# A change to a kernel

A Trainium2 kernel in raw Bass. Each change is traced through the code before it is run; then its result is given, and at the end why.

## The inputs

From the reference program:

~~~python
kernel_name = 'mk_gnn_resnorm_d2_gnn_r8_e57a64'
~~~

The reference program's inputs, by name, type and shape:

~~~text
x: float32 [12500, 64]
src: int32 [400000]
dst: int32 [400000]
L0_gnn_W1: float32 [128, 64]
L0_gnn_b1: float32 [64]
L0_gnn_W2: float32 [64, 64]
L0_gnn_b2: float32 [64]
L1_gnn_W: float32 [64, 256]
L1_gnn_att_src: float32 [1, 4, 64]
L1_gnn_att_dst: float32 [1, 4, 64]
L1_gnn_bias: float32 [64]
~~~

## The kernel

This version passes the check below. Parts that the changes do not touch are left out, as marked.

~~~python
import concourse.bass as bass
from concourse import mybir
from contextlib import ExitStack
N, E, D, H = 12500, 400000, 64, 4
P = 128
NB = -(-N // P)
LAST = N - (NB - 1) * P
TG = 8
GE = TG * P
GS = 8
TS = TG * GS
NT = E // P
NG = -(-E // GE)
NS = -(-NG // GS)
G = NS * GS
T = G * TG
EP = T * P
XW = D + 1 + H
UW = H * (D + 1)
YW = UW + H + 1
BIG = 2.0 ** 100
STEPS = G + NB - 1
AHEAD = 2 * GS - 1
PAST = AHEAD + 1
BF = 3 * D
PADNODE = 1000000
NC = -(-NT // P)
RL = NT - (NC - 1) * P
NU = -(-NC // 4)
NCH = 7
BC = NB // NCH
PAIRS = NB // 2
LENT = (TS - 1, 0)
LOAD = 8
FOURS = -(-NB // 4)
XCUT = [0, 32, 64, NB]
QCUT = [0, 32, 64, 80, NB]
EPS = 1e-5
def build(nc, x, src, dst, W1, b1, W2, b2, W, att_src, att_dst, bias, out, q_dram, x_dram, srcT_dram,
          dstT_dram, flag_dram):
    f32, i32, bf16 = mybir.dt.float32, mybir.dt.int32, mybir.dt.bfloat16
    ALU, ACT, AX = mybir.AluOpType, mybir.ActivationFunctionType, mybir.AxisListType
    ds = bass.ds
    ctx = ExitStack()
    with ctx:
        def sb(name, shape, dt=f32):
            return ctx.enter_context(nc.sbuf_tensor(name, shape, dt))
        def sem(name):
            return ctx.enter_context(nc.semaphore(name))
        state = sb("state", [P, NB * UW])
        big = sb("big", [P, 2 * TS * XW + NB * XW])
        x1 = big[:, 2 * TS * XW:].rearrange("p (b d) -> p b d", d=XW)
        Mx = x1[:, :, D + 1:XW]
        S = sb("S", [P, 5 * TG, P], bf16)
        ST = sb("ST", [P, TG, P], bf16)
        Y = sb("Y", [P, TG, YW])
        rowD = sb("rowD", [P, GE], i32)
        rowX = sb("rowX", [P, GE + 1])
        rowR = rowX[0:32, :]
        rowA = sb("rowA", [P, GE])
        rowF = rowA[0:32, :]
        idx = sb("idx", [P, 2, TS], i32)
        dstc = sb("dstc", [P, 2, TS])
        edgeM = sb("edgeM", [P, 2 * TS, H])
        edgeE = sb("edgeE", [P, 2 * TS, H + 1])
        edgeA = sb("edgeA", [P, TG, 32])
        ident = sb("ident", [P, P])
        identb = sb("identb", [P, P], bf16)
        iotaf = rowX[:, 0:P]
        blk = sb("blk", [P, NB])
        Bt = sb("Bt", [1, AHEAD + G + 2], i32)
        adst = sb("adst", [P, NB, H])
        adp = sb("adp", [P, NB, 3, H], bf16)
        adx = sb("adx", [P, TG, H])
        zz = sb("zz", [P, 2, TG, H])
        lz = sb("lz", [P, 2, TG, H])
        dw = sb("dw", [P, TG, H])
        few = sb("few", [P, 8 * H + 2 + TG // 2])
        nz = few[:, 0:3 * H].rearrange("p (a h) -> p a h", h=H)
        mnew = few[:, 3 * H:4 * H]
        dd = few[:, 4 * H:6 * H].rearrange("p (a h) -> p a h", h=H)
        ee = few[:, 6 * H:8 * H].rearrange("p (a h) -> p a h", h=H)
        warm = few[:, 8 * H:8 * H + 2]
        rel = few[:, 8 * H + 2:8 * H + 2 + TG // 2].bitcast(bf16)
        Tm = sb("Tm", [P, H, D + 1])
        usum = Tm[:, 0, 0:D]
        wsb = rowA[:, 0:H * D]
        attb = rowA[:, H * D:3 * H * D].rearrange("p (a c) -> p a c", a=2)
        w1 = rowA[0:D + 1, 3 * H * D:3 * H * D + 2 * D]
        va2 = rowA[:, 3 * H * D + 2 * D:3 * H * D + 2 * D + 4 * H]
        mv = edgeA[:, :, :].rearrange("p j c -> p (j c)")
        mean, var = mv[:, 0:NB], mv[:, NB:2 * NB]
        max_flat = edgeM[:, :, :].rearrange("p t h -> p (t h)")
        edge_flat = edgeE[:, :, :].rearrange("p t h -> p (t h)")
        b2q = max_flat[0:3, 2 * P:2 * P + TG * D // 2].bitcast(bf16)
        wf = max_flat[:, 0:2 * D].rearrange("p (a d) -> p a d", a=2)
        biasb = edge_flat[:, 400:400 + D]
        w2d = edge_flat[:, 2 * D + 2:4 * D + 2]
        onesb = edge_flat[0:3, 4 * D + 2:4 * D + 2 + P // 2].bitcast(bf16)
        Yf = Y[:, :, :].rearrange("p t d -> p (t d)")
        b2r = Yf[0:1, 0:2 * TG * D].rearrange("p (a c) -> p a c", a=2)
        b2p = Yf[0:1, 2 * TG * D:2 * TG * D + 3 * TG * D // 2].bitcast(bf16).rearrange("p (k c) -> p k c", k=3)
        pu = ctx.enter_context(nc.psum_tensor("pu", [P, 2 * 512], f32))
        ps = [ctx.enter_context(nc.psum_tensor(f"ps{i}", [P, 512], f32)) for i in range(6)]
        ps += [pu[:, 0:512], pu[:, 512:1024]]
        iotas = [ps[3][:, 0:P], ps[5][:, 0:P]]
        wb = ps[1][:, 0:TG * H].rearrange("p (t h) -> p t h", h=H)
        x0 = state[:, 0:NB * D].rearrange("p (b d) -> p b d", d=D)
        pq = state[:, NB * D:4 * NB * D].bitcast(bf16).rearrange("p (x b k d) -> p x b k d", x=2, k=3, d=D)
        acc = state[:, :].rearrange("p (b h d) -> p b h d", h=H, d=D + 1)
        g0 = big[:, 0:TS * BF].bitcast(bf16).rearrange("p (t k d) -> p t k d", k=3, d=D)
        g0r = big[:, 0:TS * BF].bitcast(bf16).rearrange("p (t d) -> p t d", d=BF)
        g1 = big[:, 0:2 * TS * XW].rearrange("p (t d) -> p t d", d=XW)
        h1 = Yf[:, 0:TG * D].rearrange("p (t d) -> p t d", d=D)
        az1 = Yf[:, TG * D:2 * TG * D].rearrange("p (t d) -> p t d", d=D)
        az2 = Yf[:, 2 * TG * D:3 * TG * D]
        h2 = ps[1][:, :]
        h2p = rowX[:, 0:3 * TG * D // 2].bitcast(bf16).rearrange("p (k c) -> p k c", k=3)
        h1T = rowA[:, 0:4 * P].rearrange("p (t e) -> p t e", e=P)
        Sf = S[:, 3 * TG:5 * TG, :].rearrange("p t n -> p (t n)").bitcast(f32).rearrange("p (t n) -> p t n", n=P)
        FLAGS = E // P
        edges = big[:, 2 * TS * (BF // 2):2 * TS * (BF // 2) + FLAGS + 1]
        rows_i = big[:, 0:NC * P].bitcast(i32)
        rows_f = big[:, NC * P:2 * NC * P]
        srcT = big[:, 2 * NC * P:2 * NC * P + T].bitcast(i32)
        dstT = big[:, 2 * NC * P + T:2 * NC * P + 2 * T]
# ... lines 127 to 144 left out
        LAGS = [{"rel": 0, "S": 0, "stp": 0, "sts": 0, "z0": 0, "z1": 0, "az0": 0,
                 "az1": 0, "h0": 1, "h1": 1, "htp": 1, "hts": 1, "z2": 1, "az2": 1,
                 "h2": 2, "hi": 2, "rest": 2, "mid": 2, "lo": 3, "U": 3, "us": 4, "acc": 4},
                {"rel": 0, "S": 0, "stp": 0, "sts": 1, "ad": 1, "adx": 2, "zz": 2,
                 "lz": 2, "dw": 2, "w": 2, "sf0": 2, "sf1": 3, "y0": 3, "y1": 3, "U0": 3, "U1": 3, "nz": 4,
                 "nl": 4, "np": 4, "mnew": 4, "dd": 4, "e": 4, "mb": 4, "tm": 4, "old": 5, "acc": 5}]
        L = [{n: sem(f"l{l}_{n}") for n in LAGS[l]} for l in range(2)]
        class Turn:
            def __init__(self, eng, l, sn, r=0, b=0, tail=-1):
                self.eng, self.l, self.sn, self.r, self.b, self.tail = eng, l, sn, r, b, tail
                self.values = {}
            def has(self, lag):
                return lag > self.tail
            def after(self, stage, back):
                if back not in self.values:
                    value = self.sn + (PAST + 1 - back)
                    self.values[back] = value if isinstance(value, int) else self.eng.snap(value)
                self.eng.wait_ge(L[self.l][stage], self.values[back])
        class Past:
            def __init__(self, eng, name, n, top):
                self.eng, self.top = eng, top
                self.regs = [eng.alloc_register(f"{name}{j}") for j in range(n)]
                for x in self.regs:
                    eng.reg_mov(x, 0)
            def back(self, n):
                return self.eng.snap(self.regs[n - 1], min_val=0, max_val=self.top)
            def push(self, value):
                for a, b in zip(self.regs[::-1], self.regs[-2::-1]):
                    self.eng.reg_mov(a, b)
                self.eng.reg_mov(self.regs[0], value)
        def tails(eng, l, turn):
            for k in range(max(LAGS[l].values())):
                turn(Turn(eng, l, STEPS + k, tail=k))
        def prime(eng, l, names):
            for n in names.split():
                eng.sem_inc(L[l][n], PAST - LAGS[l][n])
# ... lines 181 to 196 left out
        def supers(eng, body):
            with eng.Fori(0, NS // 2) as q:
                body(q * 2, q, 0)
                body(q * 2 + 1, q, 1)
            if NS % 2:
                body(NS - 1, NS // 2, 0)
        def apart(eng):
            eng.sem_inc(idle, 1)
        class Walk:
            def __init__(self, eng, name):
                self.eng = eng
                self.first, self.last, self.ahead = [eng.alloc_register(f"{name}_{x}") for x in ("first", "last", "ahead")]
                eng.reg_mov(self.first, 0)
                eng.reg_mov(self.last, self.block(AHEAD + 1))
                eng.reg_mov(self.ahead, 0)
            def block(self, at):
                return self.eng.value_load(Bt[0:1, ds(at, 1)], min_val=0, max_val=NB - 1)
# ... lines 214 to 227 left out
            def steps(self, l, i, turn, arrive=None, between=None):
                apart(self.eng)
                with self.eng.Fori(0, GS if between is None else GS - 1) as r:
                    self.group(l, i, r, turn, arrive)
                if between is not None:
                    between()
                    apart(self.eng)
                    self.group(l, i, GS - 1, turn, arrive)
        @block.sync
        def _(sp):
# ... lines 238 to 249 left out
            for h in range(2):
                sp.dma_start(wsb[h * D:(h + 1) * D, :], W[:, :]).then_inc(s["load"], 16)
            sp.dma_start(biasb[:, :], bias.rearrange("(a d) -> a d", a=1).to_broadcast([P, D])).then_inc(s["load"], 16)
            sp.dma_start(attb[:, 0, :], att_src.rearrange("a h d -> a (h d)").to_broadcast([P, H * D])
                         ).then_inc(s["load"], 16)
            sp.dma_start(attb[:, 1, :], att_dst.rearrange("a h d -> a (h d)").to_broadcast([P, H * D])
                         ).then_inc(s["load"], 16)
            def q_chunk(k):
                sp.wait_ge(tab0["v"], -(-QCUT[k + 1] // 4))
                sp.dma_start(q_dram.rearrange("(b p) d -> p b d", p=P)[:, QCUT[k]:QCUT[k + 1], :],
                             pq[:, 1, QCUT[k]:QCUT[k + 1], :, :].rearrange("p b k d -> p b (k d)")
                             ).then_inc(s["q_out"], 16)
# ... lines 262 to 280 left out
            def chunk(l, i, half):
                sp.wait_ge(gdone, i + (l * NS + 1))
                sp.dma_start(idx[:, half, :], srcT_dram[:, ds(i * TS, TS)]).then_inc(idx_in[half], 16)
                sp.wait_ge(fredge_flatd, i + (l * NS + 1))
                sp.dma_start(dstc[:, half, :], dstT_dram[:, ds(i * TS, TS)]).then_inc(dst_in[half], 16)
            numbers = [rowD[32:33, k * P:(k + 1) * P] for k in range(2)]
            picked = [sp.alloc_register(f"row{j}") for j in range(LOAD)]
            def row_numbers(l, i, half):
                sp.dma_start(numbers[half], src[ds(i * GE * GS + LENT[l] * P, P)].rearrange("(a e) -> a e", a=1)
                             ).then_inc(row_no[half], 16)
            def buffer_free(l, i):
                r = LENT[l] // TG
                gone = sp.value_load(Bt[0:1, ds(i * GS + r, 1)], min_val=0, max_val=NB - 1)
                sp.wait_ge(L[l]["y1" if l else "z1"], sp.snap(i * GS + gone + (r + PAST - AHEAD)))
            def fetch_rows(l, half, lo, hi):
                for a in range(lo, hi, LOAD):
                    sp.reg_load(picked, numbers[half][:, a:a + LOAD])
                    for j in range(LOAD):
                        row = sp.snap(picked[j], min_val=0, max_val=N - 1)
                        o = (g1 if l else g0r)[a + j:a + j + 1, half * TS + LENT[l], :]
                        sp.dma_start(o, (x_dram if l else q_dram)[ds(row, 1), :]).then_inc(rows_here[l][half][j % 2], 16)
            ROWCUT = [min(P, LOAD * -(-P * r // (LOAD * (GS - 1)))) for r in range(GS)]
# ... lines 303 to 390 left out
                    def steps_before(r):
                        gone = pool.value_load(Bt[0:1, ds(i * GS + r, 1)], min_val=0, max_val=NB - 1)
                        return pool.snap(i * GS + gone + (r + PAST - AHEAD))
# ... lines 394 to 410 left out
        def _(dve):
            v = nc.vector
            count = [0]
            def link(ins):
                count[0] += 1
                ins.then_inc(vch, 1)
                dve.wait_ge(vch, count[0])
# ... lines 418 to 438 left out
            def rows(k):
                dve.wait_ge(s["rows_in"], 32 * (k + 1))
                if k:
                    dve.wait_ge(s["rt"], NU)
                link(v.tensor_copy(rows_f[:, 0:(NC - 1) * P], rows_i[:, 0:(NC - 1) * P]))
                v.tensor_copy(rows_f[0:RL, (NC - 1) * P:NC * P],
                              rows_i[0:RL, (NC - 1) * P:NC * P]).then_inc(s["rf"], 1)
# ... lines 446 to 459 left out
            def four(ap, n):
                return ap[:, 0:n * P].rearrange("p (b x d) -> p x b d", x=2, d=D)
# ... lines 462 to 480 left out
            def hv(ap, h):
                return ap[:, h * 4:(h + 1) * 4, :]
            def places(k, half):
                k.after("S", 1)
                v.tensor_scalar(rel[:, :], dstc[:, half, ds(k.r * TG, TG)], blk[:, ds(k.b, 1)], None,
                                ALU.subtract).then_inc(L[k.l]["rel"], 1)
            def onehot(k, buf):
                k.after("rel", 0)
                v.tensor_tensor(S[:, ds(buf, TG), :], iotas[k.l][:, :].unsqueeze(1).to_broadcast([P, TG, P]),
                                rel[:, :].unsqueeze(2).to_broadcast([P, TG, P]),
                                ALU.is_equal).then_inc(L[k.l]["S"], 1)
            blocks = Past(dve, "block", 4, NB - 1)
            def turn0(half):
                m = L[0]
                def turn(k):
                    if k.has(4):
                        k.after("U", 4)
                        k.after("acc", 5)
                        v.tensor_reduce(usum[:, :], ps[6][:, 0:BF].rearrange("p (k d) -> p d k", k=3),
                                        AX.X, ALU.add).then_inc(m["us"], 1)
                    if k.has(3):
                        k.after("mid", 3)
                        v.tensor_tensor(h2p[:, 2, :], h2, h2p[:, 1, :], ALU.subtract).then_inc(m["lo"], 1)
                    if k.has(0):
                        places(k, half)
                        onehot(k, (k.sn % 4) * TG)
                        k.peek()
                    elif k.has(3):
                        k.after("lo", 3)
                    if k.has(4):
                        b = blocks.back(4 - max(k.tail, 0))
                        k.after("us", 4)
                        v.tensor_tensor(x0[:, ds(b, 1), :], x0[:, ds(b, 1), :], usum[:, :].unsqueeze(1),
                                        ALU.add).then_inc(m["acc"], 1)
                    if k.has(1):
                        for h in range(2):
                            k.after(f"az{h}", 1)
                            v.tensor_tensor(hv(h1, h), ps[4 + h][:, 0:256].rearrange("p (t d) -> p t d", d=D),
                                            hv(az1, h), ALU.max).then_inc(m[f"h{h}"], 1)
                    if k.has(2):
                        k.after("az2", 2)
                        k.after("lo", 3)
                        v.tensor_tensor(h2, ps[7][:, :], az2, ALU.max).then_inc(m["h2"], 1)
                        k.after("hi", 2)
                        v.tensor_tensor(h2, h2, h2p[:, 0, :], ALU.subtract).then_inc(m["rest"], 1)
                    if k.has(0):
                        blocks.push(k.b)
                return turn
            walk0 = Walk(dve, "walk0")
            def steps0(i, q, half):
                dve.wait_ge(dst_in[half], (q + 1) * 16)
                walk0.steps(0, i, turn0(half))
                dve.sem_inc(fredge_flatd, 1)
# ... lines 534 to 546 left out
            link(v.tensor_tensor(edges[:, 0:FLAGS], whole[:, 1:FLAGS + 1], whole[:, 0:FLAGS], ALU.not_equal))
            v.tensor_scalar(edges[:, 0:FLAGS], edges[:, 0:FLAGS], -BIG, None, ALU.mult).then_inc(s["flag"], 1)
            supers(dve, steps0)
            tails(dve, 0, turn0(0))
            dve.wait_ge(L[0]["acc"], STEPS + PAST)
            prime(dve, 1, "y1")
            dve.wait_ge(s["flag_out"], 32)
            link(v.memset(x1[:, :, D:D + 1], 1.0))
            def chunk_of(ap, c):
                return ap[:, c * BC:(c + 1) * BC]
            def centre(y, c, base):
                mm = mean[:, c * BC:(c + 1) * BC]
                link(v.tensor_reduce(mm, y, AX.X, ALU.add))
                link(v.tensor_scalar(mm, mm, 1.0 / D, None, ALU.mult))
                v.tensor_tensor(y, y, mm.unsqueeze(2).to_broadcast([P, BC, D]), ALU.subtract).then_inc(centred, 1)
            def spreads(c, base):
                vv = var[:, c * BC:(c + 1) * BC]
                dve.wait_ge(squared, base + c + 1)
                link(v.tensor_reduce(vv, ln_t[c % 2], AX.X, ALU.add))
                v.tensor_scalar(vv, vv, 1.0 / D, EPS, ALU.mult, ALU.add).then_inc(spread, 1)
            def scale(y, c, base):
                vv = var[:, c * BC:(c + 1) * BC]
                dve.wait_ge(rooted, base + c + 1)
                link(v.reciprocal(vv, vv))
                v.tensor_tensor(y, y, vv.unsqueeze(2).to_broadcast([P, BC, D]), ALU.mult).then_inc(normed, 1)
            def logits(c):
                dve.wait_ge(tab1["m"], c + 1)
                po = ps[6 + c % 2][:, 0:BC * 2 * H].rearrange("p (b e) -> p b e", e=2 * H)
                v.tensor_copy(adst[:, c * BC:(c + 1) * BC, :], po[:, :, H:2 * H])
                v.tensor_copy(x1[:, c * BC:(c + 1) * BC, D + 1:XW], po[:, :, 0:H]).then_inc(tab1["v"], 1)
            centre(chunk_of(x0, 0), 0, 0)
            for c in range(NCH):
# ... lines 579 to 581 left out
                if c:
                    logits(c - 1)
                scale(chunk_of(x0, c), c, 0)
            logits(NCH - 1)
            dve.wait_ge(tab1["v"], NCH)
# ... lines 587 to 592 left out
            for h in range(H):
                link(v.tensor_copy(acc[:, :, h, :], x1[:, :, 0:D + 1]))
            dve.wait_ge(x_out, 16 * NCH)
            link(v.tensor_tensor(Mx[:, :, :], Mx[:, :, :], adst[:, :, :], ALU.add))
            link(v.scalar_tensor_tensor(Mx[:, :, :], Mx[:, :, :], 0.2, Mx[:, :, :], ALU.mult, ALU.max))
            link(v.tensor_tensor(x1[:, :, 0:D], x1[:, :, 0:D], biasb.unsqueeze(1).to_broadcast([P, NB, D]), ALU.add))
            link(v.memset(S[:, :, :], 0.0))
            link(v.tensor_copy(iotas[1][:, :], iotas[0][:, :]))
            link(v.memset(rowR[:, 0:1], -BIG))
            link(v.memset(rowR[:, GE:GE + 1], -BIG))
            link(v.memset(ps[0][:, :], 0.0))
            link(v.memset(ps[2][:, :], 0.0))
            link(v.memset(ps[6][:, :], 0.0))
            link(v.memset(ps[7][:, :], 0.0))
            link(v.memset(Y[:, :, :], 0.0))
            link(v.memset(mnew[:, :], 0.0))
            link(v.memset(warm[:, :], 0.0))
            link(v.memset(wb[:, :, :], 0.0))
            link(v.memset(Tm[:, :, :], 0.0))
            link(v.memset(ee[:, :, :], 1.0))
            dve.sem_inc(sgv, 1)
            prime(dve, 1, "rel S adx zz lz dw y0 nz nl np mnew dd old acc")
            dve.sem_inc(clean, 1)
            def arrived(i, q, half):
                dve.wait_ge(gath[half], q * (16 * (TS - 1)) + 16 * (TS - 1))
                for a in range(2):
                    dve.wait_ge(rows_here[1][half][a], q * (8 * P) + 8 * P)
                dve.sem_inc(gdone, 1)
                gt = g1[:, half * TS:(half + 1) * TS, D + 1:XW].rearrange("p (g j) h -> p j h g", j=TG)
                v.tensor_copy(edgeA[:, :, :].rearrange("p j (h g) -> p j h g", h=H), gt).then_inc(sgv, 1)
                dve.wait_ge(row_in, i * (16 * H) + 16 * H)
                v.tensor_scalar(rowF[0:GS, :], rowR[0:GS, 1:GE + 1], -1.0, None, ALU.is_lt).then_inc(sgv, 1)
            def maxima(i, half):
                def lk(n, ins):
                    ins.then_inc(dvs, 1)
                    dve.wait_ge(dvs, i * 4 + n)
                dve.wait_ge(sgp, i * 2 + 1)
                pf = [ps[3][0:32, :], ps[4][0:32, :]]
                for h in range(2):
                    lk(1 + h, v.tensor_tensor_scan(pf[h], rowR[:, h * 512:h * 512 + 512], pf[h],
                                                   -BIG if h == 0 else pf[0][:, 511:512], ALU.add, ALU.max))
                rowM = rowD[0:32, :].bitcast(f32)
                for h in (1, 0):
                    a = v.tensor_tensor_scan(rowM[:, h * 512:h * 512 + 512][:, ::-1],
                                             rowR[:, h * 512 + 1:h * 512 + 513][:, ::-1], pf[h][:, ::-1],
                                             -BIG if h == 1 else rowM[:, 512:513], ALU.add, ALU.max)
                    a.then_inc(sgv, 1)
                    if h:
# ... lines 641 to 645 left out
                v.tensor_copy(edgeM[:, own, :].rearrange("p (g j) h -> p j h g", j=TG), pm).then_inc(dvs, 1)
                v.tensor_scalar(edgeE[:, own, H].rearrange("p (g j) -> p j g", j=TG), fl, BIG, None, ALU.mult)
                dve.wait_ge(dvs, i * 4 + 3)
                lk(4, v.tensor_tensor(edgeE[:, own, 0:H].rearrange("p (g j) h -> p j h g", j=TG),
                                      edgeM[:, own, :].rearrange("p (g j) h -> p j h g", j=TG), fl.unsqueeze(2).to_broadcast([P, TG, H, GS]), ALU.mult))
                dve.sem_inc(sgv, 1)
            tiles = Past(dve, "tile", 3, 2 * TS - TG)
            blocks1 = Past(dve, "blk", 5, NB - 1)
            def weigh(k, h, at):
                k.after(f"U{h}", 4)
                rows = slice(h * 4, h * 4 + 4)
                v.tensor_tensor(Y[:, rows, 0:UW].rearrange("p t (h d) -> p t h d", h=H),
                                g1[:, ds(at + h * 4, 4), 0:D + 1].unsqueeze(2).to_broadcast([P, 4, H, D + 1]),
                                wb[:, rows, :].unsqueeze(3).to_broadcast([P, 4, H, D + 1]),
                                ALU.mult).then_inc(L[1][f"y{h}"], 1)
            def turn1(half):
                m = L[1]
                def turn(k):
                    t = max(k.tail, 0)
                    if k.has(3):
                        at = tiles.back(3 - t)
                        k.after("w", 3)
                        weigh(k, 0, at)
                    if k.has(0):
                        k.peek()
                    if k.has(5):
                        ab = acc[:, ds(blocks1.back(5 - t), 1), :, :].rearrange("p b h d -> p (b h) d")
                        k.after("e", 5)
                        v.tensor_tensor(ab, ab, ee[:, 0, :].unsqueeze(2).to_broadcast([P, H, D + 1]), ALU.mult
                                        ).then_inc(m["old"], 1)
                    if k.has(3):
                        weigh(k, 1, at)
                    if k.has(5):
                        k.after("old", 5)
                        k.after("tm", 5)
                        v.tensor_tensor(ab, ab, Tm[:, :, :], ALU.add).then_inc(m["acc"], 1)
                    if k.has(2):
                        here = tiles.back(2 - t)
                        zf = zz[:, :, :, :].rearrange("p a t h -> p (a t h)")
                        k.after("ad", 2)
                        v.tensor_reduce(adx[:, :, :],
                                        ps[2][:, 0:TG * 3 * H].rearrange("p (t k h) -> p t h k", k=3, h=H),
                                        AX.X, ALU.add).then_inc(m["adx"], 1)
                    if k.has(4):
                        b = blocks1.back(4 - t)
                        mb = Mx[:, ds(b, 1), :]
                        ends = pu[:, ds((k.sn % 2) * 512, YW)]
                        k.after("U1", 4)
                        v.tensor_tensor(nz[:, 0:1, :], ends[:, UW:UW + H].unsqueeze(1), adst[:, ds(b, 1), :],
                                        ALU.add).then_inc(m["nz"], 1)
                    if k.has(2):
                        k.after("adx", 2)
                        v.tensor_tensor(zz[:, 0], g1[:, ds(here, TG), D + 1:XW], adx[:, :, :], ALU.add)
                        v.tensor_tensor(zz[:, 1], edgeM[:, ds(here, TG), :], adx[:, :, :], ALU.add
                                        ).then_inc(m["zz"], 1)
                    if k.has(4):
                        k.after("nz", 4)
                        v.scalar_tensor_tensor(nz[:, 1, :], nz[:, 0, :], 0.2, nz[:, 0, :], ALU.mult, ALU.max
                                               ).then_inc(m["nl"], 1)
                    if k.has(2):
                        k.after("zz", 2)
                        v.scalar_tensor_tensor(lz[:, :, :, :].rearrange("p a t h -> p (a t h)"), zf, 0.2, zf,
                                               ALU.mult, ALU.max).then_inc(m["lz"], 1)
                    if k.has(4):
                        k.after("nl", 4)
                        v.scalar_tensor_tensor(nz[:, 2, :], ends[:, UW + H:YW].to_broadcast([P, H]), -BIG,
                                               nz[:, 1, :], ALU.add, ALU.add).then_inc(m["np"], 1)
                    if k.has(2):
                        k.after("lz", 2)
                        v.tensor_tensor(dw[:, :, :], lz[:, 0], lz[:, 1], ALU.subtract).then_inc(m["dw"], 1)
                    if k.has(4):
                        k.after("np", 4)
                        v.tensor_tensor(mnew[:, :].unsqueeze(1), nz[:, 2:3, :], mb, ALU.max
                                        ).then_inc(m["mnew"], 1)
                    if k.has(0):
                        places(k, half)
                    if k.has(4):
                        k.after("mnew", 4)
                        v.tensor_tensor(dd[:, 0:1, :], mb, mnew[:, :].unsqueeze(1), ALU.subtract)
                        v.tensor_tensor(dd[:, 1, :], nz[:, 2, :], mnew[:, :], ALU.subtract).then_inc(m["dd"], 1)
                    if k.has(0):
                        k.after("sf1", 3)
                        onehot(k, (k.sn % 3) * TG)
                        tiles.push(k.r * TG + half * TS)
                        blocks1.push(k.b)
                return turn
            walk1 = Walk(dve, "walk1")
            def steps1(i, q, half):
                maxima(i, half)
                dve.wait_ge(dst_in[half], (q + 1 + (NS - NS // 2 if half == 0 else NS // 2)) * 16)
                last = isinstance(i, int) and i == NS - 1
                walk1.steps(1, i, turn1(half), between=None if last else lambda: arrived(i + 1, q + half, 1 - half))
                dve.sem_inc(fredge_flatd, 1)
            arrived(0, 0, 0)
            supers(dve, steps1)
            tails(dve, 1, turn1(0))
            dve.wait_ge(L[1]["acc"], STEPS + PAST)
            link(v.tensor_scalar(Mx[:, :, :], acc[:, :, :, D], 1e-16, None, ALU.add))
            link(v.reciprocal(Mx[:, :, :], Mx[:, :, :]))
            link(v.tensor_scalar(Mx[:, :, :], Mx[:, :, :], 1.0 / H, None, ALU.mult))
            def heads(j):
                if j >= 4:
                    dve.wait_ge(fin["tp"], j - 3)
                v.tensor_tensor(o2[j % 4].rearrange("p (b h d) -> p b h d", b=2, h=H), acc[:, j * 2:j * 2 + 2, :, 0:D],
                                Mx[:, j * 2:j * 2 + 2, :].unsqueeze(3).to_broadcast([P, 2, H, D]), ALU.mult
                                ).then_inc(fin["st"], 1)
            def residual(g):
                n = min(8, NB - g * 8)
                dve.wait_ge(fin["m"], g * 4 + n // 2)
                v.tensor_tensor(x1[:, g * 8:g * 8 + n, 0:D], x1[:, g * 8:g * 8 + n, 0:D],
                                ps[6 + g % 2][:, 0:n * D].rearrange("p (b d) -> p b d", d=D), ALU.add
                                ).then_inc(fin["v"], 1)
# ... lines 758 to 773 left out
        def _(pe):
            t_ = nc.tensor
            pe.wait_ge(s["idn"], 2)
            def index_rows(k, q):
                pe.wait_ge(s["rf"], k + 1)
                u = k * NU + q
                if u >= 2:
                    pe.wait_ge(s["rc"], u - 1)
                for c in range(q * 4, min(q * 4 + 4, NC)):
                    n = P if c < NC - 1 else RL
                    last = t_.transpose(ps[u % 2][:, c % 4 * P:c % 4 * P + n], rows_f[0:n, c * P:c * P + P],
                                        ident[0:n, 0:n])
                last.then_inc(s["rt"], 1)
# ... lines 787 to 811 left out
            def transposes(k, buf):
                k.after("S", 0)
                k.after("sts", 1)
                hot = S[:, ds(buf, TG), :]
                o = ps[0][:, :].bitcast(bf16)
                for t in range(TG):
                    last = t_.transpose(o[:, t * P:t * P + P], hot[:, t, :], identb[:, :])
                last.then_inc(L[k.l]["stp"], 1)
            def turn0(half):
                m = L[0]
                def turn(k):
                    if k.has(3):
                        buf = ((k.sn + 1) % 4) * TG
                        hot = S[:, ds(buf, TG), :]
                        k.after("lo", 3)
                        k.after("us", 4)
                        for t in range(TG):
                            last = t_.matmul(ps[6][:, 0:BF].rearrange("p (k d) -> p k d", k=3), hot[:, t, :],
                                             h2p[:, :, t * D:t * D + D], start=(t == 0), stop=(t == TG - 1))
                        last.then_inc(m["U"], 1)
                    if k.has(0):
                        transposes(k, (k.sn % 4) * TG)
                    if k.has(1):
                        k.after("hts", 2)
                        for h in range(2):
                            k.after(f"h{h}", 1)
                            for j in range(2):
                                last = t_.transpose(ps[2][:, (h * 2 + j) * P:(h * 2 + j) * P + P],
                                                    h1[:, h * 4 + 2 * j:h * 4 + 2 * j + 2, :]
                                                    .rearrange("p t d -> p (t d)"), ident[:, :])
                        last.then_inc(m["htp"], 1)
                    if k.has(0):
                        k.after("sts", 0)
                        for h in range(2):
                            for j in range(3):
                                t_.matmul(ps[4 + h][:, 0:256], identb[:, :],
                                          g0[:, ds(k.r * TG + (half * TS + 4 * h), 4), j, :], start=(j == 0),
                                          stop=False, skip_group_check=True)
                            for t in range(4):
                                for j in range(3):
                                    last = t_.matmul(ps[4 + h][:, t * D:t * D + D], ST[:, h * 4 + t, :],
                                                     pq[:, 0, ds(k.b, 1), j, :], start=False,
                                                     stop=(t == 3 and j == 2), skip_group_check=True)
                            last.then_inc(m[f"z{h}"], 1)
                        k.peek()
                    if k.has(1):
                        k.after("h2", 2)
                        t_.matmul(ps[7][:, :], onesb[:, :], b2q[:, :], start=True, stop=False,
                                  skip_group_check=True)
                        k.after("hts", 1)
                        for j in range(4):
                            last = t_.matmul(ps[7][:, j * P:j * P + P], h1T[:, j, :], w2d[:, :], start=False,
                                             stop=(j == 3), skip_group_check=True)
                        last.then_inc(m["z2"], 1)
                return turn
            walk0 = Walk(pe, "pe_walk0")
            def steps0(i, q, half):
                walk0.steps(0, i, turn0(half), lambda g: pe.wait_ge(ready, g + 1))
# ... lines 870 to 894 left out
            def turn_logits(i):
                pe.wait_ge(sgv, i * 5 + 2)
                apart(pe)
                for j in range(TG):
                    last = t_.transpose(ps[3 + j // 4][0:32, (j % 4) * P:(j % 4) * P + P], edgeA[:, j, :], ident[:, :])
                last.then_inc(sgp, 1)
# ... lines 901 to 906 left out
                                 rowF[0:GS, j * P:(j + 1) * P], ident[0:GS, 0:GS])
                for h in (1, 0):
                    if h == 0:
                        pe.wait_ge(sgv, i * 5 + 5)
                        apart(pe)
                    for j in range(h * 4, h * 4 + 4):
                        last = t_.transpose(ps[4][:, j * 32:j * 32 + 32], rowM[:, j * P:(j + 1) * P], ident[0:32, 0:32])
                last.then_inc(sgp, 1)
            pe_blocks = Past(pe, "pe_block", 1, NB - 1)
            def sums(k, h):
                k.after(f"sf{h}", 3)
                k.after(f"y{h}", 3)
                bank = pu[:, ds(((k.sn + 1) % 2) * 512, YW)]
                for t in range(h * 4, h * 4 + 4):
                    last = t_.matmul(bank, Sf[:, t, :], Y[:, t, :], start=(t == 0), stop=(t == 7))
                last.then_inc(L[1][f"U{h}"], 1)
            def turn(k):
                if k.has(3):
                    k.after("tm", 5)
                    sums(k, 0)
                if k.has(1):
                    dests = adp[:, ds(pe_blocks.back(1 - max(k.tail, 0)), 1), :, :].rearrange("p b k h -> p (b k h)")
                    k.after("adx", 2)
                    k.after("sts", 1)
                    for t in range(TG):
                        last = t_.matmul(ps[2][:, t * 3 * H:(t + 1) * 3 * H], ST[:, t, :], dests,
                                         start=True, stop=True)
                    last.then_inc(L[1]["ad"], 1)
                if k.has(3):
                    sums(k, 1)
                if k.has(0):
                    k.after("S", 0)
                    k.after("sts", 1)
                    o = ps[0][:, :].bitcast(bf16)
                    hot = S[:, ds((k.sn % 3) * TG, TG), :]
                    for t in range(TG):
                        last = t_.transpose(o[:, t * P:t * P + P], hot[:, t, :], identb[:, :])
                    last.then_inc(L[1]["stp"], 1)
                    pe_blocks.push(k.b)
                    k.peek()
            walk1 = Walk(pe, "pe_walk1")
            def steps1(i, q, half):
                turn_maxima(i)
                walk1.steps(1, i, turn, between=None if isinstance(i, int) and i == NS - 1 else lambda: turn_logits(i + 1))
# ... lines 951 to 975 left out
        def _(act):
            a_ = nc.scalar
            with nc.allow_non_contiguous_dma(reason="one destination per group"):
                act.dma_start(Bt[0:1, AHEAD:AHEAD + NG], dst.rearrange("(g e) -> g e", e=64)[0::GE // 64, 0:1]
                              .rearrange("g e -> e g")).then_inc(s["b_ld"], 16)
            def rows(k):
                a = (src, dst)[k]
                if k:
                    act.wait_ge(s["rf"], 1)
                act.dma_start(rows_i[:, 0:(NC - 1) * P].rearrange("p (c e) -> p c e", e=P),
                              a[0:(NC - 1) * P * P].rearrange("(c p e) -> p c e", p=P, e=P)
                              ).then_inc(s["rows_in"], 16)
                act.dma_start(rows_i[0:RL, (NC - 1) * P:NC * P],
                              a[(NC - 1) * P * P:E].rearrange("(p e) -> p e", e=P)).then_inc(s["rows_in"], 16)
            def index_rows(k, q):
                act.wait_ge(s["rt"], k * NU + q + 1)
                n = min(4 * P, NT - q * 4 * P)
                a_.copy((srcT, dstT)[k][:, q * 4 * P:q * 4 * P + n], ps[(k * NU + q) % 2][:, 0:n]
                        ).then_inc(s["rc"], 1)
            def four(ap, n):
                return ap[:, 0:n * P].rearrange("p (b x d) -> p x b d", x=2, d=D)
            for k in range(FOURS + 2):
                if k < FOURS:
                    n = min(4, NB - k * 4)
                    act.wait_ge(tab0["tp"], k + 1)
                    if k >= 2:
                        act.wait_ge(tab0["m"], k - 1)
                    a_.copy(stT[k % 2][0:D, 0:n * P], ps[4 + k % 2 * 2][0:D, 0:n * P]).then_inc(tab0["tc"], 1)
                if 1 <= k <= FOURS:
                    a = k - 1
                    n = min(4, NB - a * 4)
                    act.wait_ge(tab0["m"], a + 1)
                    a_.copy(pq[:, :, a * 4:a * 4 + n, 0, :], four(ps[5 + a % 2 * 2], n)).then_inc(tab0["p0"], 1)
                if k >= 2:
                    a = k - 2
                    n = min(4, NB - a * 4)
                    act.wait_ge(tab0["r"], a + 1)
                    a_.copy(pq[:, :, a * 4:a * 4 + n, 1, :], four(res[a % 2], n)).then_inc(tab0["p1"], 1)
                if k == 2:
                    rows(0)
# ... lines 1016 to 1022 left out
            def to_sbuf(k):
                k.after("stp", 0)
                a_.copy(ST[:, :, :], ps[0][:, :].bitcast(bf16).rearrange("p (t n) -> p t n", t=TG)
                        ).then_inc(L[k.l]["sts"], 1)
            def turn0(k):
# ... lines 1028 to 1030 left out
                if k.has(2):
                    k.after("U", 3)
                    k.after("h2", 2)
                    a_.copy(h2p[:, 0, :], h2).then_inc(m["hi"], 1)
                if k.has(1):
                    k.after("htp", 1)
                    a_.copy(h1T[:, :, :], ps[2][:, :].rearrange("p (t n) -> p t n", t=4)).then_inc(m["hts"], 1)
                if k.has(2):
                    k.after("rest", 2)
                    a_.copy(h2p[:, 1, :], h2).then_inc(m["mid"], 1)
                if k.has(0):
                    for h in range(2):
                        k.after(f"z{h}", 0)
                        a_.mul(az1[:, h * 4:h * 4 + 4, :],
                               ps[4 + h][:, 0:256].rearrange("p (t d) -> p t d", d=D), 0.01
                               ).then_inc(m[f"az{h}"], 1)
                        k.peek()
                if k.has(1):
                    k.after("z2", 1)
                    a_.mul(az2, ps[7][:, :], 0.01).then_inc(m["az2"], 1)
            walk0 = Walk(act, "act_walk0")
            def steps0(i, q, half):
                walk0.steps(0, i, turn0)
# ... lines 1054 to 1057 left out
            def square(y, c, base):
                act.wait_ge(centred, base + c + 1)
                if c >= 2:
                    act.wait_ge(spread, base + c - 1)
                a_.activation(ln_t[c % 2], y, ACT.Square).then_inc(squared, 1)
            def root(c, base):
                vv = var[:, c * BC:(c + 1) * BC]
                act.wait_ge(spread, base + c + 1)
                a_.activation(vv, vv, ACT.Sqrt).then_inc(rooted, 1)
            square(x0[:, 0:BC, :], 0, 0)
            for c in range(NCH):
# ... lines 1069 to 1071 left out
                act.wait_ge(normed, c + 1)
                a_.copy(x1[:, c * BC:(c + 1) * BC, 0:D], x0[:, c * BC:(c + 1) * BC, :]).then_inc(x1_ok, 1)
                for h, us in enumerate((range(0, 4), range(4, BC // 2))):
                    act.wait_ge(tab1["tp"], c * 2 + 1 + h)
                    if c >= 2:
                        act.wait_ge(tab1["m"], c - 1)
                    a_.copy(xT[c % 2][:, us[0] * P:(us[-1] + 1) * P], ps[4 + h][:, 0:len(us) * P]
                            ).then_inc(tab1["tc"], 1)
            act_tiles = Past(act, "act_tile", 3, 2 * TS - TG)
            act_blocks = Past(act, "act_block", 4, NB - 1)
            def ends(k, h, back):
                k.after(f"U{h}", back + 1)
                at = act_tiles.back(back - max(k.tail, 0))
                a_.copy(Y[:, h * 4:h * 4 + 4, UW:YW], edgeE[:, ds(at + h * 4, 4), :])
                a_.copy(Sf[:, h * 4:h * 4 + 4, :], S[:, ds(((k.sn + (3 - back)) % 3) * TG + 4 * h, 4), :]
                        ).then_inc(L[1][f"sf{h}"], 1)
            def turn1(half):
                m = L[1]
                def turn(k):
                    if k.has(1):
                        k.after("stp", 1)
                        a_.copy(ST[:, :, :], ps[0][:, :].bitcast(bf16).rearrange("p (t n) -> p t n", t=TG)
                                ).then_inc(m["sts"], 1)
                    if k.has(0):
                        k.peek()
                    if k.has(3):
                        ends(k, 1, 3)
                    if k.has(2):
                        k.after("dw", 2)
                        k.after("y1", 3)
                        a_.activation(wb[:, :, :], dw[:, :, :], ACT.Exp).then_inc(m["w"], 1)
                    if k.has(4):
                        k.after("dd", 4)
                        a_.activation(ee[:, :, :], dd[:, :, :], ACT.Exp).then_inc(m["e"], 1)
                        b = act_blocks.back(4 - max(k.tail, 0))
                        a_.copy(Mx[:, ds(b, 1), :], mnew[:, :].unsqueeze(1)).then_inc(m["mb"], 1)
                        k.after("e", 4)
                        for h in range(H):
                            a = a_.activation(Tm[:, h, :], pu[:, ds((k.sn % 2) * 512 + h * (D + 1), D + 1)],
                                              ACT.Copy, scale=ee[:, 1, h:h + 1])
                        a.then_inc(m["tm"], 1)
                    if k.has(2):
                        ends(k, 0, 2)
                    if k.has(0):
                        act_tiles.push(k.r * TG + half * TS)
                        act_blocks.push(k.b)
                return turn
            walk1 = Walk(act, "act_walk1")
            def steps1(i, q, half):
                a_.activation(warm[:, 1:2], warm[:, 0:1], ACT.Exp)
                walk1.steps(1, i, turn1(half))
            prime(act, 1, "sts w sf0 sf1 e mb tm")
            act.wait_ge(clean, 2)
            act.wait_ge(sgv, 6)
            supers(act, steps1)
            tails(act, 1, turn1(0))
            ready_at = {(c * BC + BC - 1) // 8 * 4 + 5: c for c in range(NCH)}
            for j in range(max(ready_at) + 2):
                if j < PAIRS:
                    act.wait_ge(fin["tp"], j + 1)
                    if j >= 2:
                        act.wait_ge(fin["m"], j - 1)
                    a_.copy(Sf[:, j % 2 * 4:j % 2 * 4 + 4, :], ps[4 + j % 2][:, :].rearrange("p (t n) -> p t n", t=4)
                            ).then_inc(fin["tc"], 1)
                if j in ready_at:
# ... lines 1137 to 1140 left out
_IN = ["x", "src", "dst", "L0_gnn_W1", "L0_gnn_b1", "L0_gnn_W2", "L0_gnn_b2", "L1_gnn_W", "L1_gnn_att_src",
       "L1_gnn_att_dst", "L1_gnn_bias"]
def kernel(**inputs):
# ... lines 1144 to 1150 left out
    for name in _IN:
        a = _np.ascontiguousarray(inputs[name])
        arrays["in_" + name] = a
        args.append(nc.dram_tensor("in_" + name, a.shape, _mybir.dt.from_np(a.dtype), kind="ExternalInput").ap())
    args.append(nc.dram_tensor("out_0", (N, D), f32, kind="ExternalOutput").ap())
    for name, shape, dt in (("q_dram", (NB * P, BF), _mybir.dt.bfloat16), ("x_dram", (NB * P, XW), f32),
                            ("srcT_dram", (P, T), i32), ("dstT_dram", (P, T), f32), ("flag_dram", (EP,), f32)):
        args.append(nc.dram_tensor(name, shape, dt, kind="Internal").ap())
# ... lines 1159 to 1162 left out
~~~

## The check

Each version is built for the chip and then run in the instruction-level simulator with its race detector on. The run must end, and the outputs must be finite and agree with the reference within bounds. A version can fail by a data race, a semaphore race, a deadlock, NaN or inf, wrong values, a read of memory that it has not written, or a refusal by the build. The simulator fills memory that was never written with NaN and refuses most reads of bytes that still belong to an earlier tile. The race detector takes semaphore waits and drains, with what follows from them, as order. Queue order serves between TensorE's matmuls and transposes, except in the row-tile case below; on another engine it does not order a compute instruction's write after an earlier compute instruction's read, whatever the distance. It also counts as data races, when nothing orders them, two engines on one PSUM bank and 32-partition quadrant, reads included; two matmuls from different row tiles of one tiling mode into one bank and quadrant; and two Pool instructions in which different Q7 cores both read or both write the same 16 partitions, the cores being counted from each operand's start partition. A wait on an engine's compute instruction covers its earlier compute instructions. Most reads of SBUF or PSUM bytes last written under another tensor's name are refused, padding included.

## Change 1, to the kernel above

~~~diff
--- before.py
+++ after.py
@@ -71,7 +71,6 @@
         Bt = sb("Bt", [1, AHEAD + G + 2], i32)
         adst = sb("adst", [P, NB, H])
         adp = sb("adp", [P, NB, 3, H], bf16)
-        adx = sb("adx", [P, TG, H])
         zz = sb("zz", [P, 2, TG, H])
         lz = sb("lz", [P, 2, TG, H])
         dw = sb("dw", [P, TG, H])
@@ -82,8 +81,7 @@
         ee = few[:, 6 * H:8 * H].rearrange("p (a h) -> p a h", h=H)
         warm = few[:, 8 * H:8 * H + 2]
         rel = few[:, 8 * H + 2:8 * H + 2 + TG // 2].bitcast(bf16)
-        Tm = sb("Tm", [P, H, D + 1])
-        usum = Tm[:, 0, 0:D]
+        usum = sb("usum", [P, D])
         wsb = rowA[:, 0:H * D]
         attb = rowA[:, H * D:3 * H * D].rearrange("p (a c) -> p a c", a=2)
         w1 = rowA[0:D + 1, 3 * H * D:3 * H * D + 2 * D]
@@ -105,6 +103,8 @@
         ps += [pu[:, 0:512], pu[:, 512:1024]]
         iotas = [ps[3][:, 0:P], ps[5][:, 0:P]]
         wb = ps[1][:, 0:TG * H].rearrange("p (t h) -> p t h", h=H)
+        keep = ps[1][:, TG * H:TG * H + H]
+        adx = ps[2][:, TG * 4 * H:TG * 5 * H].rearrange("p (t h) -> p t h", h=H)
         x0 = state[:, 0:NB * D].rearrange("p (b d) -> p b d", d=D)
         pq = state[:, NB * D:4 * NB * D].bitcast(bf16).rearrange("p (x b k d) -> p x b k d", x=2, k=3, d=D)
         acc = state[:, :].rearrange("p (b h d) -> p b h d", h=H, d=D + 1)
@@ -608,7 +608,7 @@
             link(v.memset(mnew[:, :], 0.0))
             link(v.memset(warm[:, :], 0.0))
             link(v.memset(wb[:, :, :], 0.0))
-            link(v.memset(Tm[:, :, :], 0.0))
+            link(v.memset(keep, 1.0))
             link(v.memset(ee[:, :, :], 1.0))
             dve.sem_inc(sgv, 1)
             prime(dve, 1, "rel S adx zz lz dw y0 nz nl np mnew dd old acc")
@@ -665,20 +665,23 @@
                     if k.has(3):
                         at = tiles.back(3 - t)
                         k.after("w", 3)
+                    if k.has(5):
+                        k.after("e", 5)
+                    if k.has(3):
                         weigh(k, 0, at)
                     if k.has(0):
                         k.peek()
                     if k.has(5):
                         ab = acc[:, ds(blocks1.back(5 - t), 1), :, :].rearrange("p b h d -> p (b h) d")
-                        k.after("e", 5)
-                        v.tensor_tensor(ab, ab, ee[:, 0, :].unsqueeze(2).to_broadcast([P, H, D + 1]), ALU.mult
+                        v.tensor_tensor(ab, ab, keep.unsqueeze(2).to_broadcast([P, H, D + 1]), ALU.mult
                                         ).then_inc(m["old"], 1)
                     if k.has(3):
                         weigh(k, 1, at)
                     if k.has(5):
                         k.after("old", 5)
                         k.after("tm", 5)
-                        v.tensor_tensor(ab, ab, Tm[:, :, :], ALU.add).then_inc(m["acc"], 1)
+                        tm = pu[:, ds(((k.sn + 1) % 2) * 512, UW)].rearrange("p (h d) -> p h d", h=H)
+                        v.tensor_tensor(ab, ab, tm, ALU.add).then_inc(m["acc"], 1)
                     if k.has(2):
                         here = tiles.back(2 - t)
                         zf = zz[:, :, :, :].rearrange("p a t h -> p (a t h)")
@@ -922,11 +925,11 @@
                 last.then_inc(L[1][f"U{h}"], 1)
             def turn(k):
                 if k.has(3):
-                    k.after("tm", 5)
+                    k.after("acc", 5)
                     sums(k, 0)
                 if k.has(1):
                     dests = adp[:, ds(pe_blocks.back(1 - max(k.tail, 0)), 1), :, :].rearrange("p b k h -> p (b k h)")
-                    k.after("adx", 2)
+                    k.after("zz", 2)
                     k.after("sts", 1)
                     for t in range(TG):
                         last = t_.matmul(ps[2][:, t * 3 * H:(t + 1) * 3 * H], ST[:, t, :], dests,
@@ -1102,13 +1105,14 @@
                         a_.activation(wb[:, :, :], dw[:, :, :], ACT.Exp).then_inc(m["w"], 1)
                     if k.has(4):
                         k.after("dd", 4)
-                        a_.activation(ee[:, :, :], dd[:, :, :], ACT.Exp).then_inc(m["e"], 1)
+                        a_.activation(keep, dd[:, 0, :], ACT.Exp)
+                        a_.activation(ee[:, 1, :], dd[:, 1, :], ACT.Exp).then_inc(m["e"], 1)
                         b = act_blocks.back(4 - max(k.tail, 0))
                         a_.copy(Mx[:, ds(b, 1), :], mnew[:, :].unsqueeze(1)).then_inc(m["mb"], 1)
                         k.after("e", 4)
                         for h in range(H):
-                            a = a_.activation(Tm[:, h, :], pu[:, ds((k.sn % 2) * 512 + h * (D + 1), D + 1)],
-                                              ACT.Copy, scale=ee[:, 1, h:h + 1])
+                            u = pu[:, ds((k.sn % 2) * 512 + h * (D + 1), D + 1)]
+                            a = a_.activation(u, u, ACT.Copy, scale=ee[:, 1, h:h + 1])
                         a.then_inc(m["tm"], 1)
                     if k.has(2):
                         ends(k, 0, 2)
~~~

### Trace

1. The hunks, in order.
- The `adx` SBUF tensor (128 B per partition) goes.
- `Tm` (1040 B) goes, and `usum` becomes its own [P, 64] tensor (256 B).
- `keep` is ps[1] columns 32..36, beside `wb` at 0..32. `adx` is ps[2] columns 128..160, beside the `ad` matmul output at 0..96.
- The memset of `Tm` to 0 becomes a memset of `keep` to 1.0.
- DVE `turn1`: the wait on `e` moves ahead of `weigh(k, 0, at)`, `old` multiplies by `keep`, and `acc` adds `tm` straight from `pu`.
- PE: the wait on `tm` becomes `acc` with back 5, and the wait on `adx` becomes `zz` with back 2.
- ACT: one Exp splits into two (`keep` and `ee[:, 1, :]`), and the four scaled copies work in place in `pu`.

2. What a wait means. `prime` adds PAST - lag, and every stage runs in every turn, since `has` is true for tail = -1. After turn n a stage holds 16 - lag + n + 1, and `after(stage, back)` asks for sn + 17 - back. So it waits for turn sn - back + lag. DVE `e` 5 (lag 4) names ACT turn sn-1, as does `tm` 5. PE `acc` 5 (lag 5) and `zz` 2 (lag 2) both name DVE turn sn.

3. Does a cycle arise? DVE turn sn, up to `acc`, waits for `w`, `e` and `tm` of ACT turn sn-1 and `U0`, `U1` of PE turn sn-1. Up to `zz` it adds `ad` of PE turn sn-1 and its own `adx`. Nothing there comes from PE turn sn.
 - ACT turn sn-1 reaches `e` after `dd` of DVE turn sn-1, and its earlier `ends(k, 1, 3)` wants U1 of PE turn sn-2.
 - The late DVE wait `sf1` 3 names ACT turn sn, but `ends(k, 1, 3)` precedes ACT's waits on `dw` and `dd`, and needs only U1 of PE turn sn-1.
 - ACT's last wait, `U0` 3 in `ends(k, 0, 2)`, names PE turn sn, which needs DVE `acc` of turn sn. That chain also ends.

4. Counts at turn 0. PE wants `acc` = 12: the prime gives 11 and DVE turn 0 gives the twelfth. PE wants `zz` = 15: the prime gives 14 and DVE turn 0 one more. DVE wants `e` = 12 and `tm` = 12, and ACT primes both with 12. Both newly watched semaphores are incremented only by DVE, prime included. The final `STEPS + PAST` on `acc` still equals 11 + STEPS + 5.

5. Bank parity of `tm`. Step s is summed by PE in turn s+3 into (s+4)%2 = s%2, scaled by ACT in turn s+4 at (s+4)%2, and added by DVE in turn s+5 at (s+6)%2. For s = 7 all three name bank 1.
 At turn 0 DVE adds `pu[512:772]`, which `v.memset(ps[7][:, :], 0.0)` zeroed, and multiplies by keep = 1.0, so `acc` is unchanged. ACT turn 0 scales the zeroed ps[6]. PE's first sums use a zeroed S, hence zero. The warm-up arithmetic therefore equals the old one.

6. `pu` bank conflicts and overwrites. In turn 8:
 - DVE adds from bank 1 (step 3) after `tm` 5, then reads `ends` of step 4 in bank 0 after U1.
 - PE writes bank 1 (step 5) only after `acc` of turn 8.
 - ACT rewrites bank 0 after `dd` of turn 8, which follows `nz` and `np`, the last readers of `ends`.
 - In turn 9 DVE adds bank 0 after `tm`, reads bank 1, and PE enters bank 0 only after that `acc`.
 The removed PE wait on `tm` is implied, because `acc` is issued after DVE's wait on `tm`. The next group opens with `start=(t == 0)`, which overwrites at t = 0 and sets the bits, so ACT's in-place data cannot leak into it. The Trainium skill's PSUM page says ScalarE writes leave those bits alone.

7. ps[1], shared by ACT and DVE. Could ACT write `keep` while DVE reads `wb`?
 - ACT turn sn writes `wb` after `y1` 3 of DVE turn sn. `old` is issued before `weigh(k, 1, at)`, so the `y1` increment covers both weighs and the read of `keep`.
 - ACT writes `keep` after `dd` of that turn, later still.
 - DVE's next access is `weigh(k, 0, at)` of turn sn+1. Waiting for `w` alone would leave ACT's `keep` write open against this read, but `k.after("e", 5)` now precedes it. `e` sits on the second Exp, whose completion covers the first.
 - In the tails, tail 3 and 4 have no weigh; `old` keeps its own `e` wait, and ACT at tail 3 still waits for `dd`. No pair is open.

8. ps[2], shared by PE and DVE. DVE turn sn reduces columns 0..96 into `adx` and then reads `adx` twice in the two `zz` adds. PE's matmuls of turn sn start after `k.after("zz", 2)`, whose increment is on the second add and covers the first. The old wait on `adx` would have let PE into the bank during those reads.
 DVE turn sn+1 reenters after `ad`, which also orders its rewrite of `adx` after the `zz` reads. The matmuls use `start=True` on columns 0..96 and do not touch the data at 128..160. Turn 0 finds ps[2] zeroed by `v.memset(ps[2][:, :], 0.0)`.

9. Same-engine hazards. ACT rewrites `ee[:, 1, :]` in turn sn, while its own scaled copies of turn sn-1 read it as scale. Queue order does not cover that, but DVE waits for `tm` before `acc`, later issues `dd`, and ACT waits for `dd`. The read of `ee` follows `k.after("e", 4)`. `mnew` and `Mx`, shared between ACT and DVE, rest on the same `tm` wait. The four in-place copies address disjoint 65-column pieces, each reading exactly what it rewrites. `ab` for `acc` still follows `old`.

10. Operand rules. The PSUM page allows at most one PSUM tensor input to a VectorE instruction: `old` has `ab` in SBUF and `keep` in PSUM, `acc` has `ab` and `tm`, the `zz` adds have `g1` or `edgeM` and `adx`, and the weighs have `g1` and `wb`. All PSUM writes are fp32. `keep` is [P, 4] and matches `dd[:, 0, :]`; `tm` spans 260 columns as 4 × 65 and stays in one bank. `scale=ee[:, 1, h:h + 1]` remains in SBUF. No Pool instruction gains a PSUM operand in the printed lines.

11. First writers and names. `keep` is memset under ps1 before `clean`; `tm` is written under `pu`, through its slices ps[6] and ps[7]. `usum` is written by its reduce before the add that waits for `us`. `ee[:, 0, :]` is no longer updated, and its only printed reader has moved to `keep`. SBUF shrinks by 912 B.

12. Group boundaries. `keep` must outlive `maxima`, which in its printed lines uses ps[3] and ps[4]. The home of `fl`, in `turn_maxima` and `maxima`, is left out and not guessed at. `wb` in the same bank already had to survive there, and `adx` is dead between turns.

13. Weighing. No printed line opens a race, a cycle or a changed value. The riskiest new access is ACT's write of `keep` in the bank from which DVE reads `wb`; `k.after("e", 5)` placed before `weigh(k, 0, at)` closes it, with `y1` and `dd` closing the other direction. Next comes `adx` in PE's bank, closed by `k.after("zz", 2)`. What remains is the unseen lines and the builder's handling of one more register-held offset on DVE. The forecast is a pass.

Verdict before the run: it passes the check (chance of passing: 88 in 100).

### Result

The version passed the check. It also gave the right result on a Trainium2 chip.

## Why change 1 passed

A near version failed with a data race:

~~~text
PsumBankConflict: PSUM bank conflict (core 0): Activation WRITE(ps1) and the earlier DVE READ(ps1) both use PSUM bank 3, partitions 0-31, and nothing orders them: the earlier instruction is DVE instruction #13395 and engine Activation is only synchronized with DVE instructions through #13394.
Prior Instruction I-11259 : DVE TensorTensor out=[dt.float32@state_set:R[DVE_tmp_11264][[25480, 128], [1, 260]]] in=[dt.float32@state_set:R[DVE_tmp_11264][[25480, 128], [1, 260]], dt.float32@ps1_set+32:[[512, 128], [1, 4], [0, 65]]] op=AluOpType.mult  update:S[l1_old]++1
[cut]
~~~

From that version to this one:

~~~diff
--- before.py
+++ after.py
@@ -666,5 +666,7 @@
                         at = tiles.back(3 - t)
                         k.after("w", 3)
+                    if k.has(5):
                         k.after("e", 5)
+                    if k.has(3):
                         weigh(k, 0, at)
                     if k.has(0):
~~~

`keep` and `wb` share ps[1], which ACT writes and DVE reads. The place most likely to break is the drain of the pipeline.

In tails 3 and 4, `has(3)` is false but `has(5)` is true: DVE issues no `weigh`, yet `old` still reads `keep`. This version puts `k.after("e", 5)` under its own `if k.has(5):`, so `old` always follows the Exp that writes `keep`. In ordinary turns the same wait also stands before `weigh(k, 0, at)`.

The near version had that wait under `if k.has(3)`. Its message names the multiply by `ps1_set+32`, which is `old` reading `keep`, as DVE #13395, with Activation synchronized only through #13394. A tail turn has no `has(0)` work, so in tails 0 to 3 DVE ends it with the `dd` pair. Likely #13394 is the `dd` subtract of tail 2, for which ACT waits before `a_.activation(keep, dd[:, 0, :], ACT.Exp)`, and #13395 is the first DVE instruction of tail 3. The code has the same gap at tail 4, which the printed message does not show.

The deciding rule, that two engines on one bank and quadrant need an order, is in the check and the message. The PSUM page also has such overlaps raising an error on trn2.

The trace in hindsight. The forecast was right. Step 7 decided it: it covered both the ordinary turns and the drain, noting that "tail 3 and 4 have no weigh; `old` keeps its own `e` wait". That is the exact spot where the near version failed.

Step 10 is false where it says "All PSUM writes are fp32": the PE transposes write bf16 through `o = ps[0][:, :].bitcast(bf16)`. The new PSUM writes (`keep`, `adx`, the in-place scaled copies) are all fp32.

Step 12 rested partly on left-out lines of `maxima` and `turn_maxima`. The pass settles that doubt for the simulator, along with step 13's doubt about the added register-held offset on DVE; the chip run gave the right result as well.

To carry over. When an operand moves into a PSUM bank that another engine writes, evaluate each `has(...)` guard around its wait in every drain turn, and check that the wait runs wherever the read runs.
